# A change to a kernel

A Trainium2 kernel in raw Bass. Each change is traced through the code before it is run; then its result is given, and at the end why.

## The inputs

From the reference program:

~~~python
kernel_name = 'mk_gnn_preln_d1_gnn_r32_7f1e64'
_drawn_inputs = setup_inputs
def setup_inputs(seed: int=0):
    np.random.seed(seed)
    _w = jnp.asarray
    def _rec_inputs():
        import jax
        import jax.numpy as jnp
        _gk = jax.random.key(seed)
        x = -0.0003929 + 0.9999 * jax.random.normal(jax.random.fold_in(_gk, 1), (512, 1024), jnp.float32)
        _s = jax.random.randint(jax.random.fold_in(_gk, 2), (4096,), 0, 512, jnp.int32)
        _d = jax.random.randint(jax.random.fold_in(_gk, 3), (4096,), 0, 512, jnp.int32)
        _loop = jnp.arange(512, dtype=jnp.int32)
        src = jnp.concatenate([_s, _d, _loop])
        dst = jnp.concatenate([_d, _s, _loop])
        _o = jnp.argsort(dst, stable=True)
        src = src[_o]
        dst = dst[_o]
        return (x, src, dst)
    x, src, dst = _rec_inputs()
    def _L0_gnn_setup():
        import jax, jax.numpy as jnp
        import numpy as np
        NH, NO = (128, 384)
        N = NH + NO
        E_HH, E_OO, E_HO = (256, 1280, 512)
        E = E_HH + E_OO + E_HO
        D = 1024
        key = jax.random.key(seed)
        ks = jax.random.split(key, 12)
        w = lambda k, s: jax.random.normal(k, s, jnp.float32) * 0.02
        return {'n_f': jax.random.normal(ks[0], (N, D), jnp.float32), 'W_hh': w(ks[1], (2 * D, D)), 'b_hh': jnp.zeros((D,), jnp.float32), 'W_oo': w(ks[2], (2 * D, D)), 'b_oo': jnp.zeros((D,), jnp.float32), 'W_ho': w(ks[3], (2 * D, D)), 'b_ho': jnp.zeros((D,), jnp.float32), 'W_a': w(ks[4], (D, 1)), 'b_a': jnp.zeros((1,), jnp.float32), 'W_hn': w(ks[5], (2 * D, D)), 'b_hn': jnp.zeros((D,), jnp.float32), 'W_on': w(ks[6], (2 * D, D)), 'b_on': jnp.zeros((D,), jnp.float32), 'edge_src': jax.random.randint(ks[7], (E,), 0, N, jnp.int32), 'edge_dst': jax.random.randint(ks[8], (E,), 0, N, jnp.int32)}
    _L0_gnn_all = _L0_gnn_setup()
    _L0_gnn_in = {k: v for k, v in _L0_gnn_all.items() if k in ('W_hh', 'b_hh', 'W_oo', 'b_oo', 'W_ho', 'b_ho', 'W_a', 'b_a', 'W_hn', 'b_hn', 'W_on', 'b_on')}
    del _L0_gnn_all
    return {'x': x, 'src': src, 'dst': dst, 'L0_gnn_W_hh': _L0_gnn_in['W_hh'], 'L0_gnn_b_hh': _L0_gnn_in['b_hh'], 'L0_gnn_W_oo': _L0_gnn_in['W_oo'], 'L0_gnn_b_oo': _L0_gnn_in['b_oo'], 'L0_gnn_W_ho': _L0_gnn_in['W_ho'], 'L0_gnn_b_ho': _L0_gnn_in['b_ho'], 'L0_gnn_W_a': _L0_gnn_in['W_a'], 'L0_gnn_b_a': _L0_gnn_in['b_a'], 'L0_gnn_W_hn': _L0_gnn_in['W_hn'], 'L0_gnn_b_hn': _L0_gnn_in['b_hn'], 'L0_gnn_W_on': _L0_gnn_in['W_on'], 'L0_gnn_b_on': _L0_gnn_in['b_on']}
def setup_inputs(seed=0):
    import zlib
    import numpy as np
    out = dict(_drawn_inputs(seed))
    spreads = {'L0_gnn_b_hh': (0.0, 2.0),
     'L0_gnn_b_oo': (0.0, 2.0),
     'L0_gnn_b_ho': (0.0, 0.8),
     'L0_gnn_b_hn': (0.0, 0.1),
     'L0_gnn_b_on': (0.0, 0.1)}
    factors = {'L0_gnn_W_hh': 8.0, 'L0_gnn_W_oo': 8.0, 'L0_gnn_W_ho': 6.667, 'L0_gnn_W_a': 6.285}
    for name, (base, spread) in spreads.items():
        noise = np.random.default_rng([zlib.crc32(name.encode()), seed]).standard_normal(out[name].shape)
        drawn = base * np.exp(spread * noise) if base else spread * noise
        out[name] = jnp.asarray(drawn.astype(out[name].dtype))
    for name, factor in factors.items():
        out[name] = (out[name] * factor).astype(out[name].dtype)
    return out
~~~

## The kernel

This version passes the check below. Parts that the changes do not touch are left out, as marked.

~~~python
import concourse.bass as bass
from concourse import mybir
from contextlib import ExitStack
P = 128
N, D = 512, 1024
NB = N // P
KT = D // P
HALF = 512
NHALF = D // HALF
E_HH, E_OO = 256, 1280
E_HO = 8704 - E_HH - E_OO
T_HH, T_OO, T_HO = E_HH // P, E_OO // P, E_HO // P
T_ALL = T_HO + T_OO + T_HH
T_NODE = T_HO + T_OO
KC = 4
PH_HO, PH_OO, PH_HH, PH_TOP, PH_G = 0, 8, 16, 24, 32
PARTS = (tuple(range(T_HO // 2)), tuple(range(T_HO, T_NODE)), tuple(range(T_HO // 2, T_HO)), tuple(range(T_NODE, T_ALL)))
PART_BANKS = (2, 6, 2, 6)
PART_ENDS = (14, 19, 33, 34)
COUNTED = sum(PARTS, ())
HOTS = 16
# ... lines 22 to 24 left out
SPLIT = 3
TR_BANK = (0, 1, 0, 1)
OUT_BANK = (2, 3, 4, 5, 6, 7, 2, 3)
# ... lines 28 to 38 stand in the diff
EMPTY = -3.0e38
TINY = 1.0e-30
EPS = 1e-5
UNSPLIT = (*range(PH_HH, PH_TOP), *range(PH_TOP, PH_G, 2))
IN_PARTS = tuple(c for c in range(CHUNKS) if c not in UNSPLIT)
def order(c):
# ... lines 45 to 47 left out
def column(n):
    if n < T_HO:
        return HO_RUNS[n % SLOTS] + n // SLOTS
    n -= T_HO
# ... lines 52 to 57 stand in the diff
    f32, f32r, bf16, f16 = mybir.dt.float32, mybir.dt.float32r, mybir.dt.bfloat16, mybir.dt.float16
    i32, i16 = mybir.dt.int32, mybir.dt.int16
    ALU = mybir.AluOpType
    ACT = mybir.ActivationFunctionType
    AX = mybir.AxisListType
    def dram(name, shape):
        return nc.dram_tensor(name, shape, f32, kind="Internal").ap()
    h_dram = dram("h_dram", (N, D))
    node_tab = {"ho": (dram("p_ho", (N, D)), dram("q_ho", (N, D))),
                "oo": (dram("p_oo", (N, D)), dram("q_oo", (N, D)))}
    pair_tab = {k: dram(f"pairs_{k}", (N * N, 1)) for k in ("ho", "oo", "hh", "ho_odd", "oo_odd")}
    with ExitStack() as ctx:
        def sb(name, shape, dt):
            return ctx.enter_context(nc.sbuf_tensor(name, shape, dt))
# ... lines 72 to 77 left out
        def sem(name):
            return ctx.enter_context(nc.semaphore(name))
        h_t = sb("h_t", [P, 2, KT, N], f32r)
# ... lines 81 to 84 left out
        gath = sb("gath", [P, 2, SLOTS, D], f32)
        feat, partial = shared(("feat", [P, 2 * KT, E_HH], f32), ("partial", [P, NB, D], f32))
        count_rows, g_on_left, h_sb = shared(("count_rows", [P, NB, 4, N], bf16),
                                                      ("g_on_left", [P, 2, NB, HALF], f32r),
                                                      ("h_sb", [P, NB, D], f32))
        sums_buf, att_t, stage = shared(("sums_buf", [P, 2, 2, 2, N], i32), ("att_t", [P, 2, NB, N], f32r),
                                        ("stage", [P, 2, NB, HALF], f32))
        rows = count_rows.rearrange("p b s n -> p (b s n)")
        row_dst = rows.rearrange("p (g j m) -> p g j m", g=HOTS, j=2)
        def row_src(g):
            return step_rows[:, STEPS // SPLIT * upper(PH_HH - SPLIT + g % STEPS // (STEPS // SPLIT)) + g % (STEPS // SPLIT)]
        step_sums = sums_buf[:, 1]
# ... lines 97 to 103 stand in the diff
        bias_rows = bias_parts[0:8, 1]
        bias_raw = feat[0:8, 0:4].rearrange("p k e -> p (k e)")
        pick = sb("pick", [8, 4, P], f32r)
        row_of = sb("row_of", [8, 6], f32)
        g_split = [(g_on_left[:, 0], g_on_left[:, 1]), (g_on_right[:, :], g_raw[:, 0]), (g_raw[:, 1], w_hi[:, 2]),
# ... lines 109 to 111 left out
        ba = sb("ba", [P, 1], f32)
        ident = sb("ident", [P, P], f32)
        warm = sb("warm", [P, 1], f32)
        node_row = sb("node_row", [P, N], f16)
        i_src = sb("i_src", [P, T_ALL], i32)
# ... lines 117 to 127 left out
        logit_half = sb("logit_half", [P, NHALF, T_HH], f32)
        logit_hh = sb("logit_hh", [P, T_HH], f32)
# ... lines 130 to 132 left out
        peak = sb("peak", [P, 8, NB], f32)
        den = sb("den", [P, 2, NB], f32)
        edge_p, edge_q = gath[:, 0], gath[:, 1]
        x_sb = gath[:, 0]
        tab_sb = [stage[:, 0], gath[:, 0, 0:2, :].rearrange("p a (b n) -> p (a b) n", n=N), stage[:, 1]]
        ho_odd = [gath[:, a, SLOTS - 1].rearrange("p (b n) -> p b n", n=N) for a in range(2)]
        oo_odd = gath[:, 0, 2:4, :].rearrange("p a (b n) -> p (a b) n", n=N)
        att = gath[:, 1, 2:4, :].rearrange("p a (b n) -> p (a b) n", n=N)
        bank = [ctx.enter_context(nc.psum_tensor(f"bank{i}", [P, HALF], f32)) for i in range(8)]
        s_x = [sem(f"x_landed{b}") for b in range(NB)]
        s_idx, s_const, s_bias, s_tabs = sem("indices_landed"), sem("constants_landed"), sem("bias_landed"), sem("pair_tables_cleared")
        s_warm = sem("warm_ready")
        s_empty, s_iota, s_index = sem("empty_ready"), sem("iota_ready"), sem("index_ready")
        s_var, s_std, s_norm, s_h = sem("variance_ready"), sem("std_ready"), sem("norm_ready"), sem("h_ready")
        s_bhi, s_brow, s_hblock, s_rows = sem("bias_hi_ready"), sem("bias_rows_ready"), sem("h_block_ready"), sem("bias_rows_landed")
        s_hd, s_hh_rows = sem("h_stored"), sem("hh_rows_landed")
        s_tr, s_thi, s_tlo, s_feat = sem("transposed"), sem("transposed_hi"), sem("transposed_lo"), sem("features_ready")
        s_raw = [sem(f"raw_landed{i}") for i in range(RAW)]
        s_whi, s_wlo, s_wused = sem("weights_hi"), sem("weights_lo"), sem("weights_used")
        s_pev, s_qev, s_qright = sem("p_evacuated"), sem("q_evacuated"), sem("q_right_blocks")
        s_pst, s_qst = sem("p_stored"), sem("q_stored")
        s_steps, s_diff = sem("src_steps_ready"), sem("counts_ready")
# ... lines 155 to 160 stand in the diff
        s_hhlog, s_hhscat = sem("hh_logits_ready"), sem("hh_scattered")
        s_hhhalf = sem("hh_half_logits")
        s_part = sem("partial_ready")
        s_xre, s_ghi, s_glo = sem("x_reloaded"), sem("g_hi_ready"), sem("g_lo_ready")
        s_tab = {0: sem("table_loaded_ho"), 2: sem("table_loaded_hh")}
        s_block = [[sem(f"oo_{kind}_block_loaded{b}") for b in range(NB)] for kind in ("even", "odd")]
        s_peak, s_exp, s_att, s_attr = sem("peak_ready"), sem("exp_ready"), sem("att_ready"), sem("att_transposed")
        s_athi, s_atlo = sem("att_hi"), sem("att_lo")
        s_fin, s_out, s_stored = sem("product_ready"), sem("out_ready"), sem("out_stored")
        s_dve = sem("vector_step")
        block = ctx.enter_context(nc.Block())
        def blocks(t):
            return t.rearrange("(b p) d -> p b d", p=P)
        @block.sync
        def _(sp):
# ... lines 176 to 185 left out
            sp.dma_start(wa[:, :], w_a.to_broadcast((P, D))).then_inc(s_const, 16)
            sp.dma_start(ba[:, :], b_a.to_broadcast((P, 1))).then_inc(s_const, 16)
            sp.dma_start(bias[:, 0], biases[0:1, :].to_broadcast((P, D))).then_inc(s_bias, 16)
            for n in range(4):
                sp.dma_start(bias_raw[2 * n:2 * n + 2], biases[n + 1:n + 2, :].to_broadcast((2, D))).then_inc(s_rows, 16)
# ... lines 191 to 228 left out
            sp.wait_ge(s_stored, 16 * NB * NHALF)
        @block.scalar
        def _(act):
# ... lines 232 to 236 left out
            def split_hi(c, parts=(0, 1)):
                act.wait_ge(s_raw[c % RAW], 16 * (c // RAW + 1))
                if c >= SPLIT:
                    act.wait_ge(s_wused, IN_PARTS[order(c) - SPLIT] + 1)
                for n in parts:
                    k = slice(n * KC // 2, (n + 1) * KC // 2)
                    nc.scalar.activation(w_hi[:, upper(c), k], raw[:, c % RAW, k], ACT.Copy).then_inc(s_whi, 1)
# ... lines 244 to 252 left out
            def transposed_hi(first):
                for k in range(first, first + KT // 2):
                    act.wait_ge(s_tr, k + 1)
                    nc.scalar.activation(h_t[:, 0, k], bank[k][:, :], ACT.Copy).then_inc(s_thi, 1)
            transposed_hi(0)
# ... lines 258 to 282 stand in the diff
                    act.wait_ge(s_qev, Q_EVACS[1] + b + 1)
                    act.dma_start(blocks(node_tab["ho"][1])[:, b, HALF:D], stage[:, 1, b]).then_inc(s_qst, 16)
                    if b == NB - 2:
# ... lines 286 to 306 stand in the diff
                    act.wait_ge(s_wused, PH_HH - SPLIT + 1 + g // (STEPS // SPLIT))
                else:
                    act.wait_ge(s_oused, g - STEPS + 1)
# ... lines 310 to 313 left out
            def evacuate_sums(n):
                act.wait_ge(s_oused, PART_ENDS[n])
                act.wait_ge(s_qst, Q_STORES[4])
                if n >= 2:
                    act.wait_ge(s_diff, n - 1)
                for b in range(2):
# ... lines 320 to 348 stand in the diff
            for g in range(2 * STEPS // SPLIT, T_ALL // 2):
                src_steps(g)
                for n in range(2):
# ... lines 352 to 358 left out
            def evacuate_top(half):
                act.wait_ge(s_wused, PH_TOP + 4 * half + 4)
# ... lines 361 to 370 left out
            def g_hi(q):
                act.wait_ge(s_wused, PH_G + 2 * q + 2)
                if q == 1:
                    act.wait_ge(s_part, 2)
                for b in range(NB):
                    i = nc.scalar.activation(g_split[q][0][:, b], bank[4 * (q % 2) + b][:, :], ACT.Copy)
                i.then_inc(s_ghi, 1)
            def exps(kind, ready, bias_at):
                act.wait_ge(s_peak, ready)
                for b in range(NB):
                    nc.scalar.activation(tab_sb[kind][:, b], tab_sb[kind][:, b], ACT.Exp,
                                         bias=peak[:, bias_at, b:b + 1]).then_inc(s_exp, 1)
            g_hi(0)
            split_hi(36)
            split_hi(37)
            g_hi(1)
            split_hi(38)
            split_hi(39)
# ... lines 389 to 395 stand in the diff
                nc.scalar.activation(peak[:, 7, b:b + 1], peak[:, 3, b:b + 1], ACT.Exp, bias=peak[:, 2, b:b + 1]
                                     ).then_inc(s_exp, 1)
                nc.scalar.activation(tab_sb[1][:, b], tab_sb[1][:, b], ACT.Exp, bias=peak[:, 5, b:b + 1]).then_inc(s_exp, 1)
            def upper_att(n):
                act.wait_ge(s_attr, n + 1)
                nc.scalar.activation(att_hi[:, ORDER[n]], bank[TR_BANK[n]][:, :], ACT.Copy).then_inc(s_athi, 1)
# ... lines 402 to 407 stand in the diff
            upper_att(2)
            upper_att(3)
        @block.vector
        def _(dve):
            steps = [0]
            def step(i):
                steps[0] += 1
                i.then_inc(s_dve, 1)
                dve.wait_ge(s_dve, steps[0])
            def variance(b):
# ... lines 418 to 422 left out
                nc.vector.tensor_scalar(rstd[:, 0, b:b + 1], mv[:, b, 1:2], EPS, None, ALU.add).then_inc(s_var, 1)
            for b in range(0, NB, 2):
# ... lines 425 to 434 left out
                nc.vector.scalar_tensor_tensor(out=rstd[:, 3, pair], in0=mv[:, pair, 0], scalar=-1.0, in1=r,
                                               op0=ALU.mult, op1=ALU.mult).then_inc(s_norm, 1)
            def split_lo(c, parts=(0, 1)):
                for n in parts:
                    dve.wait_ge(s_whi, 2 * order(c) + (n + 1))
                    for k in range(n * KC // 2, (n + 1) * KC // 2):
                        i = nc.vector.tensor_tensor(w_lo[:, c % RAW, k], raw[:, c % RAW, k],
                                                    w_hi[:, upper(c), k].bitcast(f32), ALU.subtract)
                    i.then_inc(s_wlo, 1)
# ... lines 444 to 450 left out
            dve.sem_inc(s_pev, 1)
# ... lines 452 to 467 left out
            step(i)
            nc.vector.scalar_tensor_tensor(out=q_index[:, :], in0=same[:, :], scalar=UNCHANGED, in1=f_dst[:, 0:T_NODE],
                                           op0=ALU.mult, op1=ALU.add)
            nc.vector.scalar_tensor_tensor(out=cell[:, :], in0=f_dst[:, 0:T_NODE], scalar=float(N),
# ... lines 472 to 488 stand in the diff
                dve.wait_ge(s_esum, n + 1)
# ... lines 490 to 506 stand in the diff
            step(nc.vector.tensor_scalar(flip, odd, -1.0, None, ALU.mult))
            for n in range(4):
                nc.vector.tensor_scalar(pick[:, n], node_row[0:8, 0:P], 0.0, row_of[:, n:n + 1], ALU.mult, ALU.add)
# ... lines 510 to 518 stand in the diff
                for j in range(2):
                    t = COUNTED[2 * g + j]
                    i = nc.vector.tensor_scalar(row_dst[:, g % HOTS, j], node_row[:, 0:2 * P], dst_at[:, 0, t:t + 1],
                                                dst_at[:, 1, t:t + 1], ALU.is_equal, ALU.mult)
# ... lines 523 to 525 left out
            def unpack(n, kind, pairs, spare, again):
                dve.wait_ge(s_cev, n + 1)
                sums = step_sums[:, n % 2]
                nc.vector.tensor_tensor(pairs[:, :, 1:N], sums[:, :, 1:N], sums[:, :, 0:N - 1], ALU.subtract)
                for b in range(2):
                    i = nc.vector.tensor_tensor(pairs[:, b, 0:1], sums[:, b, 0:1], sums[:, b, N - 1:N], ALU.add)
                step(i)
                step(nc.vector.tensor_scalar(spare, pairs, 13, None, ALU.logical_shift_right))
                low, high = counts[:, kind, 0:NB:2], counts[:, kind, 1:NB:2]
                if again:
                    step(nc.vector.tensor_scalar(halves(pairs), halves(pairs), 2 * PACK - 1, None, ALU.bitwise_and))
                    nc.vector.tensor_tensor(low, low, halves(pairs), ALU.add)
                    i = nc.vector.scalar_tensor_tensor(out=high, in0=spare, scalar=2.0, in1=high, op0=ALU.mult, op1=ALU.add)
                else:
                    nc.vector.tensor_scalar(low, halves(pairs), 2 * PACK - 1, None, ALU.bitwise_and)
                    i = nc.vector.tensor_scalar(high, spare, 2.0, None, ALU.mult)
                step(i)
                dve.sem_inc(s_diff, 1)
            hots = [0]
            def one_hots(n):
                for g in range(hots[0], min(hots[0] + n, T_ALL // 2)):
                    one_hot(g)
                hots[0] += n
            done = [0]
            def tiles(n):
# ... lines 551 to 573 stand in the diff
                    i = nc.vector.scalar_tensor_tensor(out=bank[4 * half + e][:, :], in0=bank[4 * half + e][:, :], scalar=0.0,
                                                       in1=wa[:, half * HALF:(half + 1) * HALF],
                                                       op0=ALU.max, op1=ALU.mult,
# ... lines 577 to 584 stand in the diff
            tiles(1)
            for n in range(3):
                one_hots(2)
                tiles(1)
            one_hots(1)
            tiles(1)
            for n in range(2):
# ... lines 592 to 633 stand in the diff
            tiles(2)
            split_lo(36)
            tiles(1)
            g_lo(0)
            tiles(2)
# ... lines 639 to 660 stand in the diff
                    i = nc.vector.tensor_tensor(tab_sb[kind][:, b], tab_sb[kind][:, b], counts[:, kind, b], ALU.mult)
            step(i)
            for b in ORDER:
                i = nc.vector.tensor_tensor(tab_sb[0][:, b], tab_sb[0][:, b], tab_sb[2][:, b], ALU.add)
            step(i)
            def late_peak(b):
                at = slice(b, b + 1)
# ... lines 668 to 673 left out
                nc.vector.scalar_tensor_tensor(out=bias2[:, at], in0=minus_m[:, at], scalar=ba[:, 0:1], in1=ba[:, 0:1],
                                               op0=ALU.subtract, op1=ALU.add).then_inc(s_peak, 1)
# ... lines 676 to 711 left out
        def _(pe):
            def products(to, hi, lo, c, k, first, last):
                w_high, w_low = w_hi[:, upper(c), k], w_lo[:, c % RAW, k]
                nc.tensor.matmul(to, hi, w_high, start=first, stop=False)
                nc.tensor.matmul(to, hi, w_low, start=False, stop=False)
                return nc.tensor.matmul(to, lo, w_high, start=False, stop=last)
            pe.wait_ge(s_iota, 1)
            def transpose_h(b, first, n):
                pe.wait_ge(s_h, b + 1)
                for k in range(first, first + n):
                    i = nc.tensor.transpose(bank[k][:, b * P:(b + 1) * P], h_sb[:, b, k * P:(k + 1) * P], ident[:, :])
                    if b == NB - 1:
                        i.then_inc(s_tr, 1)
# ... lines 725 to 729 left out
            def add_bias(to, n, half):
                nc.tensor.matmul(to, pick[:, n], bias_rows[:, half * HALF:(half + 1) * HALF], start=True, stop=False)
            def weights(chunk, k):
                if k % (KC // 2) == 0:
                    pe.wait_ge(s_wlo, 2 * order(chunk) + (k // (KC // 2) + 1))
            def right_products():
                for b in range(NB):
                    for j in range(2):
                        for k in range(KC):
                            kk = KC * j + k
                            if b == 0:
                                weights(6 + j, k)
                            m = products(bank[4 + b][:, :], h_t[:, 0, kk, b * P:(b + 1) * P],
                                         h_t[:, 1, kk, b * P:(b + 1) * P], 6 + j, k, kk == 0, kk == KT - 1)
# ... lines 744 to 775 stand in the diff
                counted[0] += 1
                part = next(n for n in range(4) if g < PART_ENDS[n])
                first = PART_ENDS[part - 1] if part else 0
                if g == first and part == 1:
                    pe.wait_ge(s_qev, Q_EVACS[4])
# ... lines 781 to 784 left out
                for j in range(2):
                    for b in range(2):
                        i = nc.tensor.matmul(bank[PART_BANKS[part] + b][:, :], row_dst[:, g % HOTS, j, b * P:(b + 1) * P],
# ... lines 788 to 812 stand in the diff
                    pe.wait_ge(s_raw[c % RAW], 16 * (c // RAW + 1))
                    for k in range(KC):
                        kk = KC * j + k
                        for e in range(T_HH):
# ... lines 817 to 820 left out
                        if k == KC - 1:
                            m.then_inc(s_wused, 1)
# ... lines 823 to 889 left out
            pe.wait_ge(s_glo, 3)
# ... lines 891 to 899 left out
        def _(pool):
            nc.gpsimd.memset(warm[:, :], 1.0).then_inc(s_warm, 1)
            nc.gpsimd.memset(stage[:, 0], EMPTY).then_inc(s_empty, 1)
            nc.gpsimd.memset(ident[:, :], 0.0)
            nc.gpsimd.iota(node_row[:, :], [[1, N]], base=0, channel_multiplier=0,
                           allow_small_or_imprecise_dtypes=True).then_inc(s_node, 1)
            pool.wait_ge(s_node, 1)
            nc.gpsimd.affine_select(out=ident[:, :], in_=ident[:, :], compare_op=ALU.not_equal, fill=1.0, base=0,
# ... lines 908 to 913 stand in the diff
                    nc.gpsimd.indirect_dma_start(hh_rows[2 * side + e], None, h_dram[:, :],
                                                 bass.IndirectOffsetOnAxis(ap=nodes[:, at:at + 1], axis=0)
                                                 ).then_inc(s_hh_rows, 16)
            def p_rows(n):
                kind, slot, at = "ho" if n < T_HO else "oo", SLOT_OF[n], column(n)
                nc.gpsimd.indirect_dma_start(edge_p[:, slot], None, node_tab[kind][0][:, :],
                                             bass.IndirectOffsetOnAxis(ap=i_src[:, at:at + 1], axis=0)
                                             ).then_inc(s_prow[slot], 16)
            def q_rows(n):
                kind, slot, at = "ho" if n < T_HO else "oo", SLOT_OF[n], column(n)
                nc.gpsimd.indirect_dma_start(edge_q[:, slot], None, node_tab[kind][1][:, :],
                                             bass.IndirectOffsetOnAxis(ap=q_index[:, at:at + 1], axis=0),
                                             bounds_check=N - 1, oob_is_err=False).then_inc(s_qrow[slot], 16)
            def scatter(n):
                at = column(n)
                side = 0 if n < T_HO else 2
                kind, table = (("ho", "ho_odd", "oo", "oo_odd")[side + n % 2], side + n % 2)
                landed = (n if n < T_HO else n - T_HO) // 2
                pool.wait_ge(s_logit, n + 1)
                if landed:
                    pool.wait_ge(s_scat[table], 16 * landed)
                nc.gpsimd.indirect_dma_start(pair_tab[kind][:, :], bass.IndirectOffsetOnAxis(ap=cell[:, at:at + 1], axis=0),
# ... lines 936 to 948 stand in the diff
                    pool.wait_ge(s_pst, 64)
                    pool.wait_ge(s_qst, Q_STORES[4])
                if n in HH_STEPS:
                    e = HH_STEPS.index(n)
                    if e == 0:
                        pool.wait_ge(s_hhlog, 1)
                    else:
                        pool.wait_ge(s_hhscat, 16 * e)
                    nc.gpsimd.indirect_dma_start(pair_tab["hh"][:, :],
                                                 bass.IndirectOffsetOnAxis(ap=pair_hh[:, e:e + 1], axis=0),
# ... lines 959 to 965 stand in the diff
           L0_gnn_W_a, L0_gnn_b_a, L0_gnn_W_hn, L0_gnn_b_hn, L0_gnn_W_on, L0_gnn_b_on):
    import numpy as np
    import concourse.bacc as bacc
    from concourse.bass_utils import run_bass_kernel_spmd
# ... lines 970 to 976 stand in the diff
        "x": np.ascontiguousarray(x), "src": np.ascontiguousarray(src), "dst": np.ascontiguousarray(dst),
        "w_chunks": np.ascontiguousarray(np.concatenate(order)),
# ... lines 979 to 988 left out
~~~

## The check

Each version is built for the chip and then run in the instruction-level simulator with its race detector on. The run must end, and the outputs must be finite and agree with the reference within bounds. A version can fail by a data race, a semaphore race, a deadlock, NaN or inf, wrong values, a read of memory that it has not written, or a refusal by the build. The simulator fills memory that was never written with NaN and refuses most reads of bytes that still belong to an earlier tile.

## Change 1, to the kernel above

~~~diff
--- before.py
+++ after.py
@@ -28,11 +28,14 @@
 ORDER = (1, 2, 3, 0)
 Q_EVACS = (1, 2, 6, 7, 8)
 Q_STORES = (0, 16, 80, 96, 112)
+P_STORES = (32, 32, 64, 64)
+Q_ENDS = (6, 8, 14, 16)
 SLOTS = 5
 HO_RUNS = (0, 12, 23, 34, 45)
 OO_RUNS = (0, 3, 6, 8)
 OO_SLOTS = (1, 2, 3, 0)
 LAG = 4
+AHEAD = tuple(range(SLOTS, SLOTS + 7))
 HH_STEPS = (49, 51)
 UNCHANGED = 1024.0
 PACK = 4096
@@ -52,6 +55,7 @@
     return T_HO + OO_RUNS[n % 4] + n // 4
 SLOT_OF = [n % SLOTS if n < T_HO else OO_SLOTS[(n - T_HO) % 4] for n in range(T_NODE)]
 VISIT = [SLOT_OF[:n].count(SLOT_OF[n]) for n in range(T_NODE)]
+P_VISIT = [sum(SLOT_OF[m] == SLOT_OF[n] and m not in AHEAD for m in range(n)) for n in range(T_NODE)]
 def done_before(n):
     return max(m for m in range(n) if SLOT_OF[m] == SLOT_OF[n]) + 1
 def build(nc, x, src, dst, w_chunks, biases, w_a, b_a, out):
@@ -97,7 +101,9 @@
         counts = sb("counts", [P, 3, NB, N], i16)
         pair_steps = counts[:, 2].rearrange("p b n -> p (b n)").bitcast(i32).rearrange("p (b n) -> p b n", b=2)
         spare = counts.rearrange("p a b n -> p (a b n)").bitcast(f32).rearrange("p (a d) -> p a d", d=D)
-        hh_rows = [spare[:, 0], spare[:, 1], spare[:, 2], gath[:, 1, SLOTS - 1]]
+        quarters = rows.bitcast(f32).rearrange("p (a d) -> p a d", d=D)
+        hh_rows = [spare[:, 0], spare[:, 1], spare[:, 2], quarters[:, 3]]
+        early_p = [*(feat[:, 4 * a:4 * a + 4].rearrange("p k e -> p (k e)") for a in range(4)), *(quarters[:, a] for a in range(3))]
         g_on_right, bias, bias_parts = shared(("g_on_right", [P, NB, HALF], f32r), ("bias", [P, 2, D], f32),
                                               ("bias_parts", [P, 2, D], f32r))
         h_block = bias[:, 0].rearrange("p (k n) -> p k n", n=P)
@@ -155,6 +161,7 @@
         s_one, s_oused, s_cev = sem("onehot_ready"), sem("onehot_used"), sem("counts_evacuated")
         s_prow = [sem(f"p_rows_landed{i}") for i in range(SLOTS)]
         s_qrow = [sem(f"q_rows_landed{i}") for i in range(SLOTS)]
+        s_early = [sem(f"early_p_rows_landed{n}") for n in AHEAD]
         s_esum, s_logit = sem("edge_summed"), sem("logit_ready")
         s_scat = [sem("even_ho_scattered"), sem("odd_ho_scattered"), sem("even_oo_scattered"), sem("odd_oo_scattered")]
         s_node = sem("node_row_ready")
@@ -258,25 +265,22 @@
             split_hi(0, (1,))
             transposed_hi(KT // 2)
             act.sem_inc(s_qev, 1)
-            def store_half(tab, half, side):
-                act.dma_start(blocks(tab)[:, :, half * HALF:(half + 1) * HALF], stage[:, side]
-                              ).then_inc((s_pst, s_qst)[side], 16)
+            def store_half(kind, table, half):
+                act.dma_start(blocks(node_tab[kind][table])[:, :, half * HALF:(half + 1) * HALF], stage[:, half]
+                              ).then_inc((s_pst, s_qst)[table], 16)
             def store_p(n, kind):
                 act.wait_ge(s_pev, n + 2)
-                store_half(node_tab[kind][0], n % 2, 0)
+                store_half(kind, 0, n % 2)
             def evacuate_q(n, kind):
-                act.wait_ge(s_wused, 4 * (n + 1))
-                if n:
-                    act.wait_ge(s_qst, Q_STORES[n])
-                else:
-                    act.wait_ge(s_tabs, 80)
+                act.wait_ge(s_wused, Q_ENDS[n])
+                act.wait_ge(s_pst, P_STORES[n])
                 for b in range(NB):
-                    i = nc.scalar.activation(stage[:, 1, b], bank[4 + b][:, :], ACT.Copy)
+                    i = nc.scalar.activation(stage[:, n % 2, b], bank[4 * (n % 2) + b][:, :], ACT.Copy)
                 i.then_inc(s_qev, 1)
                 act.wait_ge(s_qev, Q_EVACS[n + 1])
-                store_half(node_tab[kind][1], n % 2, 1)
+                store_half(kind, 1, n % 2)
             def evacuate_q_right():
-                act.wait_ge(s_qst, Q_STORES[1])
+                act.wait_ge(s_pst, P_STORES[1])
                 for b in range(NB):
                     act.wait_ge(s_qright, b + 1)
                     nc.scalar.activation(stage[:, 1, b], bank[4 + b][:, :], ACT.Copy).then_inc(s_qev, 1)
@@ -286,21 +290,21 @@
                         split_hi(9)
             for c in range(1, 4):
                 split_hi(c)
+            act.wait_ge(s_rows, 64)
+            nc.scalar.activation(bias_rows, bias_raw, ACT.Copy).then_inc(s_bhi, 1)
+            split_hi(4)
             store_p(0, "ho")
-            split_hi(4)
-            evacuate_q(0, "ho")
             split_hi(5)
             split_hi(6)
+            store_p(1, "ho")
             split_hi(7)
-            store_p(1, "ho")
-            act.wait_ge(s_rows, 64)
-            nc.scalar.activation(bias_rows, bias_raw, ACT.Copy).then_inc(s_bhi, 1)
+            evacuate_q(0, "ho")
             split_hi(8)
             def evacuate_p(n):
-                act.wait_ge(s_wused, 4 * n + 2)
-                act.wait_ge(s_pst, 16 * n)
+                act.wait_ge(s_wused, 4 * n + (2, 0)[n % 2])
+                act.wait_ge(s_qst, Q_STORES[2])
                 for b in range(NB):
-                    i = nc.scalar.activation(stage[:, 0, b], bank[b][:, :], ACT.Copy)
+                    i = nc.scalar.activation(stage[:, n % 2, b], bank[4 * (n % 2) + b][:, :], ACT.Copy)
                 i.then_inc(s_pev, 1)
             def src_steps(g):
                 if g < STEPS:
@@ -320,29 +324,29 @@
                     i = nc.scalar.activation(step_sums[:, n % 2, b], bank[PART_BANKS[n] + b][:, :], ACT.Copy)
                 i.then_inc(s_cev, 1)
             def features(first):
+                act.wait_ge(s_logit, AHEAD[3] + 1)
                 for k in range(first, first + KT // 2):
                     act.wait_ge(s_tr, KT + k + 1)
-                    nc.scalar.activation(feat[:, 2 * k:2 * k + 2].rearrange("p k e -> p (k e)"), bank[k][:, :],
+                    nc.scalar.activation(feat[:, 2 * k:2 * k + 2].rearrange("p k e -> p (k e)"), bank[(k + 4) % 8][:, :],
                                          ACT.Copy).then_inc(s_feat, 1)
             act.wait_ge(s_index, 1)
             act.wait_ge(s_iota, 1)
             evacuate_q_right()
-            act.wait_ge(s_brow, 1)
-            features(0)
-            features(KT // 2)
             split_hi(10)
             split_hi(11)
             evacuate_p(2)
             store_p(2, "oo")
             split_hi(12)
             split_hi(13)
-            evacuate_q(2, "oo")
+            evacuate_p(3)
+            store_p(3, "oo")
             split_hi(14)
             split_hi(15)
-            evacuate_p(3)
-            store_p(3, "oo")
+            features(0)
+            evacuate_q(2, "oo")
             for g in range(STEPS // SPLIT):
                 src_steps(g)
+            features(KT // 2)
             for g in range(STEPS // SPLIT, 2 * STEPS // SPLIT):
                 src_steps(g)
             evacuate_q(3, "oo")
@@ -389,7 +393,6 @@
             exps(0, 1, 4)
             exps(2, 1, 4)
             g_hi(2)
-            g_hi(3)
             def late_exps(n):
                 b = ORDER[n]
                 act.wait_ge(s_peak, n + 2)
@@ -402,6 +405,7 @@
             late_exps(0)
             late_exps(1)
             upper_att(0)
+            g_hi(3)
             late_exps(2)
             upper_att(1)
             late_exps(3)
@@ -472,17 +476,21 @@
                                            in1=f_src[:, 0:T_NODE], op0=ALU.mult, op1=ALU.add)
             nc.vector.scalar_tensor_tensor(out=pair_hh[:, :], in0=f_dst[:, T_NODE:T_ALL], scalar=float(N),
                                            in1=f_src[:, T_NODE:T_ALL], op0=ALU.mult, op1=ALU.add).then_inc(s_index, 1)
-            def evacuate_p(n, half, slot):
-                dve.wait_ge(s_wused, 4 * n + 2)
+            def evacuate_p(n):
+                dve.wait_ge(s_wused, 2 * n + 2)
                 for b in range(NB):
-                    i = nc.vector.tensor_tensor(stage[:, 0, b], bank[b][:, :], bias[:, slot, bass.ds(half * HALF, HALF)],
-                                                ALU.add)
+                    i = nc.vector.tensor_tensor(stage[:, n, b], bank[4 * n + b][:, :], bias[:, 0, n * HALF:(n + 1) * HALF], ALU.add)
                 i.then_inc(s_pev, 1)
             def edges(n):
                 slot, at = SLOT_OF[n], column(n)
-                dve.wait_ge(s_prow[slot], 16 * VISIT[n] + 16)
+                if n in AHEAD:
+                    dve.wait_ge(s_early[AHEAD.index(n)], 16)
+                    p = early_p[AHEAD.index(n)]
+                else:
+                    dve.wait_ge(s_prow[slot], 16 * P_VISIT[n] + 16)
+                    p = edge_p[:, slot]
                 dve.wait_ge(s_qrow[slot], 16 * VISIT[n] + 16)
-                p, q = edge_p[:, slot], edge_q[:, slot]
+                q = edge_q[:, slot]
                 for cols in (slice(0, HALF), slice(HALF, D)):
                     i = nc.vector.tensor_tensor(p[:, cols], p[:, cols], q[:, cols], ALU.add)
                 i.then_inc(s_esum, 1)
@@ -490,17 +498,6 @@
                 nc.vector.scalar_tensor_tensor(out=p, in0=p, scalar=0.0, in1=wa[:, :], op0=ALU.max, op1=ALU.mult,
                                                accum_out=logit[:, at:at + 1]).then_inc(s_logit, 1)
             split_lo(2)
-            split_lo(3)
-            dve.wait_ge(s_bias, 16)
-            dve.wait_ge(s_tabs, 80)
-            evacuate_p(0, 0, 0)
-            for c in range(4, 7):
-                split_lo(c)
-            dve.wait_ge(s_const, 32)
-            split_lo(7)
-            dve.wait_ge(s_pst, 16)
-            evacuate_p(1, 1, 0)
-            split_lo(8)
             odd, flip = row_of[:, 4:5], row_of[:, 5:6]
             nc.vector.tensor_tensor(row_of[:, 0:4], ident[0:8, 0:8:2], ident[0:8, 1:8:2], ALU.add)
             step(nc.vector.tensor_reduce(odd, ident[0:8, 1:8:2], AX.X, ALU.add))
@@ -510,9 +507,20 @@
             dve.wait_ge(s_bhi, 1)
             nc.vector.scalar_tensor_tensor(out=bias_rows, in0=bias_rows.bitcast(f32), scalar=flip, in1=bias_raw,
                                            op0=ALU.mult, op1=ALU.add).then_inc(s_brow, 1)
+            split_lo(3)
+            dve.wait_ge(s_bias, 16)
+            dve.wait_ge(s_tabs, 80)
+            evacuate_p(0)
+            split_lo(4)
+            split_lo(5)
+            dve.wait_ge(s_const, 32)
+            evacuate_p(1)
+            split_lo(6)
+            split_lo(7)
             dve.wait_ge(s_pev, 3)
             nc.vector.tensor_tensor(h_block, h_t[:, 0, :, 0:P].bitcast(f32), h_t[:, 1, :, 0:P].bitcast(f32), ALU.add
                                     ).then_inc(s_hblock, 1)
+            split_lo(8)
             def one_hot(g):
                 if g >= HOTS:
                     dve.wait_ge(s_oused, g - HOTS + 1)
@@ -551,23 +559,6 @@
                 for t in range(done[0], done[0] + n):
                     edges(t)
                 done[0] += n
-            dve.wait_ge(s_iota, 1)
-            dve.wait_ge(s_tr, KT)
-            dve.wait_ge(s_hd, 16)
-            one_hots(HOTS)
-            split_lo(9)
-            split_lo(10)
-            tiles(7)
-            split_lo(11)
-            tiles(2)
-            split_lo(12)
-            tiles(3)
-            split_lo(13)
-            tiles(2)
-            split_lo(14)
-            tiles(3)
-            split_lo(15)
-            tiles(8)
             def weigh_hh(half):
                 dve.wait_ge(s_wused, PH_HH + 4 * half + 4)
                 for e in range(T_HH):
@@ -577,8 +568,58 @@
                                                        accum_out=logit_half[:, half, e:e + 1])
                 i.then_inc(s_hhhalf, 1)
                 dve.wait_ge(s_hhhalf, half + 1)
-            one_hots(1)
+                if half:
+                    nc.vector.tensor_tensor(logit_hh[:, :], logit_half[:, 0], logit_half[:, 1], ALU.add).then_inc(s_hhlog, 1)
+            def unpack_part(n):
+                first, second = step_sums[:, 0], step_sums[:, 1]
+                unpack(n, (0, 1, 0, 2)[n], first if n == 3 else pair_steps, second if n % 2 else first, n == 2)
+            def g_lo(q):
+                dve.wait_ge(s_ghi, q + 1)
+                if q == 1:
+                    dve.wait_ge(s_wused, PH_G + 5)
+                for b in range(NB):
+                    i = nc.vector.tensor_tensor(g_split[q][1][:, b], bank[4 * (q % 2) + b][:, :],
+                                                g_split[q][0][:, b].bitcast(f32), ALU.subtract)
+                i.then_inc(s_glo, 1)
+            pk_ho, pk_hh, m1, minus_m, bias1, bias2, minus_m1, drop_exp = (peak[:, n] for n in range(8))
+            def table_peak(kind, to):
+                return nc.vector.tensor_reduce(to, tab_sb[kind], AX.X, ALU.max)
+            def peak_hh():
+                dve.wait_ge(s_tab[2], 16)
+                table_peak(2, pk_hh)
+            def peak_ho():
+                dve.wait_ge(s_tab[0], 48)
+                for a in range(2):
+                    i = nc.vector.tensor_tensor(tab_sb[0][:, 2 * a:2 * a + 2], tab_sb[0][:, 2 * a:2 * a + 2], ho_odd[a], ALU.max)
+                step(i)
+                step(table_peak(0, pk_ho))
+                step(nc.vector.tensor_tensor(m1, pk_ho, pk_hh, ALU.max))
+                nc.vector.tensor_scalar(minus_m1, m1, -1.0, None, ALU.mult)
+                step(nc.vector.tensor_scalar(minus_m, m1, ba[:, 0:1], None, ALU.add))
+                nc.vector.tensor_scalar(bias1, minus_m, -1.0, ba[:, 0:1], ALU.mult, ALU.add).then_inc(s_peak, 1)
+            dve.wait_ge(s_iota, 1)
+            dve.wait_ge(s_tr, KT)
+            dve.wait_ge(s_hd, 16)
+            split_lo(9)
+            tiles(3)
+            split_lo(10)
+            tiles(3)
+            split_lo(11)
+            tiles(3)
+            split_lo(12)
+            tiles(4)
+            split_lo(13)
+            tiles(4)
+            split_lo(14)
             tiles(1)
+            split_lo(15)
+            tiles(2)
+            for n in range(5):
+                one_hots(3)
+                tiles(1)
+            for n in range(2):
+                one_hots(1)
+                tiles(1)
             one_hots(2)
             tiles(1)
             one_hots(1)
@@ -592,42 +633,32 @@
                 one_hots(2)
                 tiles(1)
             one_hots(1)
-            unpack(0, 0, pair_steps, step_sums[:, 0], False)
+            unpack_part(0)
             tiles(2)
             one_hots(1)
-            unpack(1, 1, pair_steps, step_sums[:, 1], False)
+            unpack_part(1)
             tiles(2)
             one_hots(1)
             weigh_hh(0)
             tiles(2)
             split_lo(25)
-            tiles(3)
+            tiles(4)
+            split_lo(27)
+            tiles(1)
             weigh_hh(1)
-            nc.vector.tensor_tensor(logit_hh[:, :], logit_half[:, 0], logit_half[:, 1], ALU.add).then_inc(s_hhlog, 1)
-            split_lo(27)
-            tiles(3)
-            unpack(2, 0, pair_steps, step_sums[:, 0], True)
+            tiles(2)
             split_lo(29)
-            tiles(3)
+            tiles(1)
+            unpack_part(2)
+            tiles(1)
             split_lo(31)
+            tiles(1)
+            split_lo(32)
             tiles(2)
-            split_lo(32)
+            unpack_part(3)
             tiles(1)
             split_lo(33)
-            tiles(1)
-            unpack(3, 2, step_sums[:, 0], step_sums[:, 1], False)
-            tiles(1)
-            def g_lo(q):
-                dve.wait_ge(s_ghi, q + 1)
-                if q == 1:
-                    dve.wait_ge(s_wused, PH_G + 5)
-                for b in range(NB):
-                    i = nc.vector.tensor_tensor(g_split[q][1][:, b], bank[4 * (q % 2) + b][:, :],
-                                                g_split[q][0][:, b].bitcast(f32), ALU.subtract)
-                i.then_inc(s_glo, 1)
-            pk_ho, pk_hh, m1, minus_m, bias1, bias2, minus_m1, drop_exp = (peak[:, n] for n in range(8))
-            def table_peak(kind, to):
-                return nc.vector.tensor_reduce(to, tab_sb[kind], AX.X, ALU.max)
+            tiles(2)
             split_lo(34)
             tiles(2)
             split_lo(35)
@@ -639,22 +670,12 @@
             split_lo(37)
             tiles(2)
             split_lo(38)
-            dve.wait_ge(s_tab[2], 16)
-            table_peak(2, pk_hh)
             tiles(1)
+            peak_hh()
             g_lo(1)
-            dve.wait_ge(s_tab[0], 48)
-            for a in range(2):
-                i = nc.vector.tensor_tensor(tab_sb[0][:, 2 * a:2 * a + 2], tab_sb[0][:, 2 * a:2 * a + 2], ho_odd[a], ALU.max)
-            step(i)
-            step(table_peak(0, pk_ho))
-            step(nc.vector.tensor_tensor(m1, pk_ho, pk_hh, ALU.max))
-            nc.vector.tensor_scalar(minus_m1, m1, -1.0, None, ALU.mult)
-            step(nc.vector.tensor_scalar(minus_m, m1, ba[:, 0:1], None, ALU.add))
-            nc.vector.tensor_scalar(bias1, minus_m, -1.0, ba[:, 0:1], ALU.mult, ALU.add).then_inc(s_peak, 1)
-            tiles(1)
+            peak_ho()
             split_lo(39)
-            tiles(T_NODE - done[0])
+            g_lo(2)
             dve.wait_ge(s_exp, 2 * NB)
             for b in ORDER:
                 for kind in (0, 2):
@@ -744,32 +765,49 @@
                         if b == NB - 1 and j == 0:
                             m.then_inc(s_wused, 1)
                     m.then_inc(s_qright, 1)
-            def node_products(base, body, i):
-                for j in range(4):
-                    if j == 0 and body + i:
-                        pe.wait_ge(s_pev, 1 + body + i)
-                    if j == 2:
-                        pe.wait_ge(s_qev, Q_EVACS[body + i])
-                        if body + i == 1:
-                            right_products()
-                            return
-                        if base == PH_OO:
-                            pe.wait_ge(s_feat, KT)
+            def node_products(base, n):
+                half = n % 2
+                for j in range(2):
+                    c = base + 2 * n + j
                     for k in range(KC):
-                        kk = KC * (j % 2) + k
-                        weights(base + 4 * i + j, k)
+                        kk = KC * j + k
+                        weights(c, k)
                         for b in range(NB):
-                            if j < 2 and body + i == 0 and (b == 0 or b > kk):
+                            to = bank[4 * half + b][:, :]
+                            if base == PH_HO and n == 0 and (b == 0 or b > kk):
                                 pe.wait_ge(s_tlo, max(kk, b) + 1)
-                            biased = base == PH_OO and j < 2
+                            biased = base == PH_OO and n < 2
                             if biased and kk == 0:
-                                add_bias(bank[b][:, :], 0, i)
-                            m = products(bank[4 * (j // 2) + b][:, :], h_t[:, 0, kk, b * P:(b + 1) * P],
-                                         h_t[:, 1, kk, b * P:(b + 1) * P], base + 4 * i + j, k, kk == 0 and not biased,
-                                         kk == KT - 1)
+                                add_bias(to, 0, half)
+                            m = products(to, h_t[:, 0, kk, b * P:(b + 1) * P], h_t[:, 1, kk, b * P:(b + 1) * P], c, k,
+                                         kk == 0 and not biased, kk == KT - 1)
+                        if base == PH_OO and n == 0 and kk == 1:
+                            pe.wait_ge(s_qev, Q_EVACS[2])
+                            pe.sem_inc(s_wused, 1)
                     m.then_inc(s_wused, 1)
-            for half in range(NHALF):
-                node_products(PH_HO, 0, half)
+                    if base == PH_OO and n >= 2 and j == 0:
+                        if n == 2:
+                            pe.wait_ge(s_hh_rows, 64)
+                            pe.wait_ge(s_pev, 5)
+                            transpose_rows(0)
+                        else:
+                            pe.wait_ge(s_qev, Q_EVACS[3])
+                            transpose_rows(KT // 2)
+            def transpose_rows(first):
+                for k in range(first, first + KT // 2):
+                    for j in range(2):
+                        side, kk = divmod(2 * k + j, KT)
+                        for e in range(T_HH):
+                            i = nc.tensor.transpose(bank[(k + 4) % 8][:, (2 * j + e) * P:(2 * j + e + 1) * P],
+                                                    hh_rows[2 * side + e][:, kk * P:(kk + 1) * P], ident[:, :])
+                    i.then_inc(s_tr, 1)
+            node_products(PH_HO, 0)
+            pe.wait_ge(s_qev, Q_EVACS[0])
+            node_products(PH_HO, 1)
+            pe.wait_ge(s_pev, 2)
+            node_products(PH_HO, 2)
+            pe.wait_ge(s_pev, 3)
+            right_products()
             counted = [0]
             def count_group():
                 g = counted[0]
@@ -788,25 +826,15 @@
                                              row_src(g)[:, j], start=(g, j) == (first, 0),
                                              stop=(g, j) == (PART_ENDS[part] - 1, 1))
                 i.then_inc(s_oused, 1)
-            def transpose_rows(first):
-                for k in range(first, first + KT // 2):
-                    for j in range(2):
-                        side, kk = divmod(2 * k + j, KT)
-                        for e in range(T_HH):
-                            i = nc.tensor.transpose(bank[k][:, (2 * j + e) * P:(2 * j + e + 1) * P],
-                                                    hh_rows[2 * side + e][:, kk * P:(kk + 1) * P], ident[:, :])
-                    i.then_inc(s_tr, 1)
-            pe.wait_ge(s_pev, 3)
-            pe.wait_ge(s_hh_rows, 64)
-            transpose_rows(0)
-            pe.wait_ge(s_qev, Q_EVACS[2])
-            pe.sem_inc(s_wused, 1)
-            transpose_rows(KT // 2)
+            pe.wait_ge(s_brow, 1)
+            pe.wait_ge(s_qev, Q_EVACS[1])
+            node_products(PH_OO, 0)
+            node_products(PH_OO, 1)
+            pe.wait_ge(s_pev, 4)
+            node_products(PH_OO, 2)
             pe.wait_ge(s_feat, KT // 2)
-            pe.wait_ge(s_brow, 1)
-            for half in range(NHALF):
-                node_products(PH_OO, 2, half)
-            pe.wait_ge(s_pev, 5)
+            node_products(PH_OO, 3)
+            pe.wait_ge(s_feat, KT)
             for half in range(NHALF):
                 for j in range(4):
                     c = PH_HH + 4 * half + j
@@ -908,6 +936,7 @@
                                     pattern=[[-1, P]], channel_multiplier=1).then_inc(s_iota, 1)
             pool.wait_ge(s_index, 1)
             pool.wait_ge(s_hd, 16)
+            pool.wait_ge(s_tr, KT)
             for side, nodes in ((0, i_src), (1, i_dst)):
                 for e in range(T_HH):
                     at = T_NODE + e
@@ -936,13 +965,17 @@
                                              logit[:, at:at + 1], None).then_inc(s_scat[table], 16)
             pool.wait_ge(s_tabs, 80)
             pool.wait_ge(s_norm, 2)
+            pool.wait_ge(s_brow, 1)
             pool.wait_ge(s_pst, 32)
             for n in range(SLOTS):
                 p_rows(n)
+            for n in AHEAD:
+                at = column(n)
+                nc.gpsimd.indirect_dma_start(early_p[AHEAD.index(n)], None, node_tab["ho"][0][:, :],
+                                             bass.IndirectOffsetOnAxis(ap=i_src[:, at:at + 1], axis=0)
+                                             ).then_inc(s_early[AHEAD.index(n)], 16)
             pool.wait_ge(s_qst, Q_STORES[2])
             for n in range(SLOTS):
-                if n == SLOTS - 1:
-                    pool.wait_ge(s_tr, 2 * KT)
                 q_rows(n)
             for n in range(LAG, T_NODE + LAG):
                 if n == T_HO:
@@ -959,7 +992,8 @@
                                                  logit_hh[:, e:e + 1], None).then_inc(s_hhscat, 16)
                 if SLOTS <= n < T_NODE:
                     pool.wait_ge(s_logit, done_before(n))
-                    p_rows(n)
+                    if n not in AHEAD:
+                        p_rows(n)
                     q_rows(n)
                 scatter(n - LAG)
 def kernel(x, src, dst, L0_gnn_W_hh, L0_gnn_b_hh, L0_gnn_W_oo, L0_gnn_b_oo, L0_gnn_W_ho, L0_gnn_b_ho,
@@ -970,7 +1004,8 @@
     def chunks(w, first, n, half):
         w = np.asarray(w).reshape(2 * KT, P, NHALF, HALF)[first:first + n * KC, :, half]
         return w.reshape(n, KC, P, HALF).transpose(0, 2, 1, 3)
-    order = [chunks(w, 0, 4, half) for w in (L0_gnn_W_ho, L0_gnn_W_oo, L0_gnn_W_hh) for half in range(NHALF)]
+    order = [chunks(w, k, 2, half) for w in (L0_gnn_W_ho, L0_gnn_W_oo) for k in (0, KT) for half in range(NHALF)]
+    order += [chunks(L0_gnn_W_hh, 0, 4, half) for half in range(NHALF)]
     order += [chunks(w, k, 1, half) for half in range(NHALF) for k in (0, KC) for w in (L0_gnn_W_hn, L0_gnn_W_on)]
     order += [chunks(w, KT, 2, half) for w in (L0_gnn_W_on, L0_gnn_W_hn) for half in range(NHALF)]
     arrays = {
~~~

### Trace

**Step 1. Hunks in order.**
- Constants: P_STORES, Q_ENDS, AHEAD = tiles 5..11, P_VISIT.
- Buffers: `quarters` views `rows` as 4 rows of D fp32. `hh_rows[3]` moves from `gath[:, 1, SLOTS - 1]` to `quarters[:, 3]`. `early_p` is 4 rows in `feat` plus quarters 0..2.
- Seven `s_early` semaphores are added.
- ACT: stores and evacuations use `stage[:, n % 2]` and banks `4 * (n % 2) + b`. `bias_rows` is made earlier, `features` reads bank `(k + 4) % 8` and waits on `s_logit`, and `g_hi(3)` moves.
- DVE: `evacuate_p(n)`, early p in `edges`, helper functions, a new tile order. `one_hots(HOTS)` is removed from the start and one-hots now begin after tile 19.
- PE: `node_products(base, n)`, with `transpose_rows` nested after chunks 12 and 14.
- Pool: wait on `s_tr` KT, wait on `s_brow`, early gathers. The wait on `s_tr` 2·KT is removed.
- Host: the chunk order.

**Step 2. Host order against PE.** `chunks(w, k, 2, half)` gives chunks 0,1 = P left, 2,3 = P right, 4,5 = Q left, 6,7 = Q right, and 8..15 the same for "oo". `c = base + 2 * n + j` with `kk = KC * j + k` reads those. They match.

**Step 3. Banks in the HO phase.** n=0 writes banks 0-3 behind the `s_tlo` waits. n=1 writes banks 4-7 after `s_qev` ≥ 1 and after kk=7 waited for `s_tlo` 8, so both transpose readers are finished. DVE `evacuate_p(0)` waits `s_wused` 2 and gives `s_pev` 2; `evacuate_p(1)` waits 4 and gives 3. n=2 reuses 0-3 after `s_pev` 2, and `right_products` reuses 4-7 after 3. Each reuse has its wait.

**Step 4. Banks in the OO phase.** `evacuate_q(0)` gives `s_qev` 2, then four right blocks give 6. n=0 starts after 2. At kk=1 PE waits for 6 and adds the missing `s_wused`, making it 8, before n=1 takes banks 4-7. ACT `evacuate_p(2)` waits 10 and `evacuate_p(3)` waits 12, giving `s_pev` 4 and 5. n=2 follows 4. After chunk 12, `pe.wait_ge(s_pev, 5)` frees banks 4-7 for k=0..3. n=3 waits `s_feat` 4. After chunk 14, `s_qev` 7 frees banks 0-3 for k=4..7. This part is sound.

**Step 5. Can these waits form a cycle?** `split_hi(10)` needs `s_wused` 8; PE supplies it at kk=1 of chunk 8, which needs only chunk 8 and `s_brow`. DVE makes `s_brow` after `split_lo(2)`, from `s_bhi`, issued by ACT after `split_hi(3)`. `split_hi(14)` and `(15)` need 12 and 13, and chunk 12's increment precedes its transposes. `features(0)` needs `s_logit` 9, reached by the three `tiles(3)`, which need only Q stores at 80. No cycle appears in the printed lines.

**Step 6. Staging.** `evacuate_q(0)` and `evacuate_q_right` wait `s_pst` 32, the full count of both P stores. ACT `evacuate_p` waits `s_qst` 80, all Q stores until then. `evacuate_q(2)` waits `s_pst` 64. The Trainium skill's DMA page says only the full count means that all data has landed; these are full totals. The DVE writes to stage follow `s_tabs` 80.

**Step 7. Early p rows in feat.** Do they overwrite `bias_raw`, also in `feat`? `pool.wait_ge(s_brow, 1)` closes that. `features` overwrites the four feat rows of tiles 5..8 only after `s_logit` 9. Tile 12 has slot 2 and P_VISIT 1 (tile 2 counts, tile 7 does not), so it waits 32 on `s_prow[2]`: the second gather.

**Step 8. Quarters against h_sb.** `rows` holds 4·4·512 bf16 = 16384 B, four 4096 B quarters over `h_sb`. The gathers wait for `s_hd` 16 and `s_tr` 8, so h has been stored and transposed. Quarters 0..2 hold tiles 9..11, consumed by DVE before its first one-hot after tile 19; the later `s_esum` waits cover them.

**Step 9. Quarter 3 against the one-hots.** `row_dst[:, g % HOTS, j]` takes 2·256 bf16 = 1024 B per g. Groups 0-3 fill quarter 0, 4-7 quarter 1, 8-11 quarter 2, and 12-15 fill quarter 3, which is `hh_rows[3]`. Its readers are `transpose_rows(KT // 2)`: k=4..7 gives `2 * k + j` = 8..15, side 1, e=1, thus `hh_rows[3]`. Those run on PE after chunk 14.

Does a DVE wait hold group 12 until then? `one_hot` waits only `if g >= HOTS`, so groups 0..15 have no wait of their own. The line count from `step(...flip...)` to `for j in range(2)` leaves no hidden line before the write.

**Step 10. Transitive order for group 12.** Five rounds of `one_hots(3)` and `tiles(1)` put group 12 in round five, after tile 23. DVE's last PE-related wait before it is in `split_lo(15)`, on `s_whi`. ACT's `split_hi(15)` waited `s_wused` ≥ IN_PARTS[12]+1 = 13, meaning chunk 12 is done. The transposes of `hh_rows[3]` come after chunk 14's increment, `s_wused` 15. ACT's waits on `s_tr` 9..16 stand in `features`, issued after `split_hi(15)`, and nothing returns them to DVE before group 12.

Tiles 18..23 are HO tiles. Their waits are `s_prow`, `s_qrow` and `s_esum`; Pool feeds them behind `s_logit` and scatter counts. The old `pool.wait_ge(s_tr, 2 * KT)` before slot 4's q gather, the one Pool line tied to finished transposes, is gone. `s_oused` first appears for group 16.

**Step 11. The gather itself.** The DMA writing quarter 3 counts on `s_hh_rows`. The printed wait is PE's, after chunk 12's increment, so 13 does not imply it. DVE's `s_early` waits are on DMAs later on the same queue, which Pool issues without waiting for the transposes of `hh_rows[3]`. So the group 12 write is unordered against the PE reads. The hidden sync lines could matter only if chunk 15's raw load waited on the transposes; no printed line suggests it.

**Step 12. Remaining places.** Rows 0..2 in `counts` are first overwritten by `unpack_part(0)` and `unpack_part(1)`, behind `s_cev`, which follows the count matmuls and hence all transposes. `g_lo(2)` waits `s_ghi` 3, which ACT issues before `late_exps`. ACT's `g_hi(3)` after `upper_att(0)` depends on lines partly left out; no fault is shown there.

**Step 13. Weighing.** Banks, stage, counts and chunk order hold. In timing, group 12 probably falls after the transposes, so values may be right, but no semaphore establishes it. The forecast is a data race on `quarters[:, 3]`, between DVE one-hot groups 12..15 and the PE transposes.

Verdict before the run: it fails with a data race (chance of passing: 14 in 100).

### Result

The version failed with a data race.

~~~text
RaceCondition: Single-core race (core 0)
WRITE(count_rows) without proper synchronization with prior op READ(count_rows) which is PE instruction #778, but this WRITE is only synchronized with PE instructions through #664.
Prior Instruction I-2436 :  PE Matmult out=[dt.float32@bank0_set+128:[[512, 128], [1, 128]]] in=[dt.float32@ident_set:[[128, 128], [1, 128]], dt.float32@count_rows_set+3072:[[4096, 128], [1, 128]]] start_tensor_calc=True stop_tensor_calc=True is_transpose=True tile_size=(128, 128) tile_position=(0, 0) 
Current Instruction I-1000 : DVE TensorScalarPtr out=[dt.bfloat16@count_rows_set+6144:[[8192, 128], [1, 256]]] in=[dt.float16@node_row_set:[[512, 128], [1, 256]], dt.float32@dst_at_set+24:[[136, 128], [1, 1]], dt.float32@dst_at_set+92:[[136, 128], [1, 1]]] op0=AluOpType.is_equal reverse0=False op1=AluOpType.mult reverse1=False apply_transpose=False is_tensor_scalar_addr=False is_scalar_tensor_tensor=False is_tensor_tensor_scan=False negate_second_output=False 
~~~

## Trying a fix

Steps 9 and 10 found this fault. The WRITE at bf16 offset 6144 is group 12 × 512, `j` = 0. The READ at fp32 offset 3072 is `quarters[:, 3]`, transposed with `kk` = 0, `e` = 1 into bank 0, hence `k` = 4. A repair must order groups 12 to 15 after all `2 * KT` counts of `s_tr`; waiting at group 12 leaves groups 0 to 11 free.

~~~diff
--- before.py
+++ after.py
@@ -523,4 +523,6 @@
             split_lo(8)
             def one_hot(g):
+                if g == 3 * HOTS // 4:
+                    dve.wait_ge(s_tr, 2 * KT)
                 if g >= HOTS:
                     dve.wait_ge(s_oused, g - HOTS + 1)
~~~

`s_tr` reaches 16 only after the last row transpose, and PE waited for `s_hh_rows` 64 before the first, so both the reads and the gather precede group 12. No cycle shows: `split_lo(15)` comes before the one-hots, and those transposes need only `s_qev` 7 and `s_feat` 4, which need no one-hot. The main risk is a second fault behind the first, for example around the new `g_lo(2)`, whose other callers may stand in left-out lines. Chance of passing: 82 in 100.

The patched version passed the check.

The run confirms that the wait closes the reported race and forms no deadlock in the check; the patched version was not run on a chip. It cures the fault and keeps the change, but gives up any overlap of groups 12 to 15, and DVE's work behind them, with the row transposes. "A repair must order" is too strong: `hh_rows[3]` could move elsewhere, and not all 16 counts are needed at group 12. Its 256 fp32 columns of quarter 3 are read only by the transposes of k=4, so `s_tr` 13 would cover it; groups 13 to 15 match k=5 to 7 and need 14 to 16. "need only" omits PE's `s_hh_rows` and `s_pev` waits and chunk 14's weights. The doubt about `g_lo(2)` guessed at left-out lines; the check named no fault there.

## Why change 1 failed

The rule is in the message: a write needs synchronisation with the earlier read on another engine. The Trainium skill's overview agrees that unsynchronised access by independent engines is a real hazard. Before the change `hh_rows[3]` was in `gath`, guarded by Pool's `s_tr` wait before slot 4's first q gather, and the one-hots never shared its bytes. A chip could transpose one-hot bits whenever DVE runs ahead; not run.

The trace in hindsight. The forecast was right, and by the true cause. Steps 9 and 10 decided it. Step 5 is false where it says the tiles "need only Q stores at 80": `edges` also waits for p rows, which Pool gathers after `s_brow` and `s_pst` 32. It is also false where it says that the increment at kk=1 "needs only chunk 8 and `s_brow`": PE first waits there for `s_qev` 6, as step 4 says. ACT gives that in `evacuate_q_right`, before `split_hi(10)`, so the cycle check still stands for the printed lines. The result settles step 11's doubt about hidden synchronisation: the write was synchronised only through #664. The gather's write to quarter 3 against the one-hot is not named by the message. Step 12's order of the count matmuls after all transposes holds: the calls of `count_group` are left out, but it is defined after `right_products()`, and the printed lines from there through `node_products(PH_OO, 3)` do not call it. Step 1 does not list the `g_lo(2)` added after `split_lo(39)`; the patched version keeps that call and passed.

To carry over. When a buffer moves into an alias of a ring of slots, convert both to bytes, find the first slot that lands on it, and trace what orders that slot's writer after the earlier reads and writes of those bytes by other engines and DMAs; the guard that only covers slot reuse does not protect the first lap.
